# A change to a kernel

A Trainium2 kernel in Tile for eight cores. Each change is traced through the code before it is run; then its result is given, and at the end why.

## The inputs

From the reference program:

~~~python
kernel_name = 'mk_adj_resnorm_d2_adj_256_068f74'
~~~

The reference program's inputs, by name, type and shape, before any split over the cores:

~~~text
x: bfloat16 [2708, 256]
adj: bfloat16 [2708, 2708]
L0_gnn_W1: bfloat16 [64, 256]
L0_gnn_W2: bfloat16 [64, 64]
L0_gnn_W3: bfloat16 [64, 256]
L0_gnn_U1: bfloat16 [2, 256, 256]
L0_gnn_U2: bfloat16 [2, 256, 256]
L0_gnn_ln_g: bfloat16 [256]
L0_gnn_ln_b: bfloat16 [256]
L1_gnn_W: bfloat16 [4, 256, 64]
L1_gnn_a: bfloat16 [4, 128, 1]
~~~

## The kernel

This version passes the check below. Parts that the changes do not touch are left out, as marked.

~~~python
import math
import concourse.bass as bass
import concourse.tile as tile
from concourse import mybir
from concourse.masks import make_identity
N = 2708
D = 256
B = 113
NB = 24
RPC = 3 * B
NP = NB * B
DUP = 21 * B
TAIL0 = N - RPC
H = 4
FO = 64
CH = 452
NCH = 6
F32 = mybir.dt.float32
I32 = mybir.dt.int32
BF16 = mybir.dt.bfloat16
ALU = mybir.AluOpType
AF = mybir.ActivationFunctionType
AX = mybir.AxisListType
GROUPS = [list(range(8))]
XW = 260
SC = 256.0
NIT2 = 10
NITF = 24
GUARD = 1e-25
BIG = 1.0e9
MAGIC = 12582912.0
WW = 268
IW = RPC + 1
L = 40
QN = NP // 4
def input_shard_spec():
    return {}
def blk_row(jt):
    return jt * B if jt < 21 else TAIL0 + (jt - 21) * B
def gather(tc, dst, src, pattern):
    with tc.collective(replica_groups=GROUPS, shared_outs=[dst], sems=1) as cc:
        (recv,) = cc.sems
        inc = cc.remote_dma_broadcast_einops(dst, src, remote_sem=recv, repeat=pattern)
        cc.wait_inc(recv, inc, acquire=[dst])
def kernel(tc, ins, outs):
    nc = tc.nc
    out = outs[0]
    x, adj = ins["x"], ins["adj"]
    W1, W2, W3 = ins["L0_gnn_W1"], ins["L0_gnn_W2"], ins["L0_gnn_W3"]
    U1, U2 = ins["L0_gnn_U1"], ins["L0_gnn_U2"]
    lng, lnb = ins["L0_gnn_ln_g"], ins["L0_gnn_ln_b"]
    GW, GA = ins["L1_gnn_W"], ins["L1_gnn_a"]
    pid = nc.partition_id()
    s0 = nc.s_assert_within(pid * RPC - ((pid + 1) >> 3) * 4, 0, TAIL0, skip_runtime_bounds_check_because="pid is in 0..7")
    from contextlib import ExitStack
    with ExitStack() as es:
        cp = es.enter_context(tc.sbuf_pool(name="const", bufs=1))
        wk = es.enter_context(tc.sbuf_pool(name="work", bufs=2))
        ps = es.enter_context(tc.psum_pool(name="ps", bufs=1))
        def mm_tile(shape, dtype=F32):
            return ps.tile(shape, dtype, tag="mm", bufs=4, name="mm")
        def acc_tile(shape, dtype=F32):
            return ps.tile(shape, dtype, tag="acc", bufs=3, name="acc")
        def bg_tile(shape, dtype=F32):
            return ps.tile(shape, dtype, tag="bg", bufs=1, name="bg")
        cnt = [0]
        def evac(dst, src):
            cnt[0] += 1
            if cnt[0] % 2:
                nc.vector.tensor_copy(dst, src)
            else:
                nc.scalar.copy(dst, src)
        nc.scalar.preload_act_table_set("natural_log_exp_and_others")
        ident = cp.tile([128, 128], BF16, name="ident")
        make_identity(nc, ident[:])
        identf = cp.tile([128, 128], F32, name="identf")
        make_identity(nc, identf[:])
        ones_b = cp.tile([128, 128], BF16, name="ones_b")
        nc.gpsimd.memset(ones_b[:], 1.0)
        w3 = cp.tile([64, D], BF16, name="w3")
        xr = cp.tile([128, NB, XW], BF16, tag="xr", name="xr")
        xo = cp.tile([128, 3, XW], BF16, name="xo")
        w1 = cp.tile([64, D], BF16, name="w1")
        w2 = cp.tile([64, 64], BF16, name="w2")
# ... lines 85 to 94 left out
        ar = cp.tile([128, 3, N], BF16, tag="ar", name="ar")
        for it in range(3):
            nc.sync.dma_start(out=ar[:B, it, :], in_=adj[bass.ds(s0 + it * B, B), :])
        u = cp.tile([128, 4, 2, D], BF16, tag="u", name="u")
# ... lines 99 to 101 left out
        g_b = cp.tile([128, D], BF16, name="g_b")
        b_b = cp.tile([128, D], BF16, name="b_b")
        nc.sync.dma_start(out=g_b[:], in_=lng[:].unsqueeze(0).to_broadcast([128, D]))
        nc.sync.dma_start(out=b_b[:], in_=lnb[:].unsqueeze(0).to_broadcast([128, D]))
        gw = cp.tile([128, 2, H, FO], BF16, name="gw")
        for h in range(H):
            nc.sync.dma_start(out=gw[:, :, h, :], in_=GW[h].rearrange("(t p) o -> p t o", p=128))
        ga = cp.tile([128, H, 128], BF16, name="ga")
        nc.sync.dma_start(out=ga[:], in_=GA.rearrange("h a o -> (h a o)").unsqueeze(0).to_broadcast([128, H * 128]).rearrange("p (h a) -> p h a", h=H))
        w3t = cp.tile([128, 2, 128], BF16, name="w3t")
# ... lines 112 to 116 left out
        w2t = cp.tile([64, 64], BF16, name="w2t")
# ... lines 118 to 120 left out
        mth = cp.tile([128, 2, 128], BF16, name="mth")
        mtl = cp.tile([128, 2, 128], BF16, name="mtl")
        for hf in range(2):
            pm = mm_tile([128, 64])
            nc.tensor.matmul(pm[:], lhsT=w1[:, hf * 128 : hf * 128 + 128], rhs=w2t[:], start=True, stop=True)
            nc.vector.tensor_copy(mth[:, hf, 0:64], pm[:])
            nc.vector.tensor_copy(mth[:, hf, 64:128], pm[:])
            nc.vector.tensor_tensor(mtl[:, hf, 0:64], pm[:], mth[:, hf, 0:64], ALU.subtract)
            nc.vector.tensor_copy(mtl[:, hf, 64:128], mtl[:, hf, 0:64])
        at = cp.tile([128, NB, IW], BF16, name="at")
        nc.gpsimd.memset(at[:, :, RPC:IW], 0.0)
        xt = cp.tile([128, 2, NP], BF16, tag="xt", name="xt")
        xot = cp.tile([128, 2, RPC], BF16, name="xot")
        def own_t(dst, src, alloc=mm_tile):
            for hf in range(2):
                pt = alloc([128, 3, B + 1], BF16)
                for it in range(3):
                    nc.tensor.transpose(pt[:, it, 0:B], src[:B, it, hf * 128 : hf * 128 + 128], ident[:B, :B])
                evac(dst[:, hf, 0:RPC].rearrange("p (k b) -> p k b", k=3), pt[:, :, 0:B])
        def x_t(t4):
            for hf in range(2):
                pt = mm_tile([128, 4, B + 1], BF16)
                for k in range(4):
                    nc.tensor.transpose(pt[:, k, 0:B], xr[:B, t4 * 4 + k, hf * 128 : hf * 128 + 128], ident[:B, :B])
                evac(xt[:, hf, t4 * 4 * B : (t4 + 1) * 4 * B].rearrange("p (k b) -> p k b", k=4), pt[:, :, 0:B])
        def adj_t(jt):
            pt = bg_tile([128, 3, B + 1], BF16)
            r = blk_row(jt)
            for it in range(3):
                nc.tensor.transpose(pt[:B, it, 0:B], ar[:B, it, r : r + B], ident[:B, :B])
            nc.scalar.copy(at[:B, jt, 0:RPC].rearrange("p (k b) -> p k b", k=3), pt[:B, :, 0:B])
            if jt == 21:
                nc.gpsimd.memset(at[0:4, 21, :], 0.0)
        kp = cp.tile([128, NP], BF16, tag="kp", name="kp")
        k2 = cp.tile([128, NP], BF16, name="k2")
# ... lines 156 to 158 left out
        q1 = cp.tile([128, IW], BF16, name="q1")
        q2 = cp.tile([128, IW], BF16, name="q2")
# ... lines 161 to 163 left out
        rinv = cp.tile([128, 3], F32, name="rinv")
        def r_step(src, own, dst, n):
            for it in range(3):
                pa = (acc_tile if n == 0 else bg_tile)([128, D + 1])
                for jt in range(NB):
                    nc.tensor.matmul(pa[:B], lhsT=at[:B, jt, it * B : (it + 1) * B], rhs=src[:B, jt, 0 : D + 1], start=jt == 0, stop=False)
                    yield
                nc.tensor.matmul(pa[:B], lhsT=ident[:B, :B], rhs=own[:B, it, 0 : D + 1], start=False, stop=True)
                if n == 0:
                    with tc.issue_after(k2_ins.ins):
                        nc.vector.reciprocal(rinv[:B, it : it + 1], pa[:B, D : D + 1])
                nc.scalar.activation(dst[:B, it, 0:D], pa[:B, 0:D], AF.Copy, scale=rinv[:B, it : it + 1])
        def take(slots, n, ins):
            with tc.issue_after(ins.ins):
                for _ in range(n):
                    next(slots, None)
        def q_split(pq):
            nc.scalar.activation(q1[:, 0:RPC], pq[:], AF.Copy, scale=SC)
            nc.vector.scalar_tensor_tensor(q2[0:64, 0:RPC], pq[0:64, :], SC, q1[0:64, 0:RPC], ALU.mult, ALU.subtract)
        junk = cp.tile([128, NP], BF16, name="junk")
# ... lines 184 to 186 left out
        ngm_ins = []
        ax_ins = []
        def logits(pl, np_, lq1, lq2, cs):
            nc.tensor.matmul(pl[:np_], lhsT=lq1, rhs=kp[:, cs], start=True, stop=False)
            return nc.tensor.matmul(pl[:np_], lhsT=lq2, rhs=k2[0:97, cs], start=False, stop=True)
        def split3(dst, src, np_):
            nc.vector.tensor_copy(dst[0], src)
            nc.vector.tensor_tensor(dst[1], src, dst[0], ALU.subtract)
            nc.vector.tensor_tensor(src, src, dst[0], ALU.subtract)
            nc.vector.tensor_tensor(dst[2], src, dst[1], ALU.subtract)
        def solve_groups(q1s, q2s, vals, nthr, slots):
            es_ = cp.tile([128, 2, QN], F32, tag="esel", name="esel")
            def sm(name, w):
                return wk.tile([128, 2] if w is None else [128, 2, w], F32, name=name)
            def b2(v, w):
                return v.unsqueeze(2).to_broadcast([128, 2, w])
            negm, negc, lr = sm("negm2", None), sm("negc2", None), sm("lr", None)
            nc.vector.tensor_scalar(negm[:], vals[:, :, 0], -1.0 / SC, None, ALU.mult)
            for g in range(2):
                for c in range(2):
                    pl = mm_tile([128, RPC])
                    for k in range(4):
                        ks = slice(k * QN + c * RPC, k * QN + (c + 1) * RPC)
                        ls = slice(k * 128, (k + 1) * 128)
                        nc.tensor.matmul(pl[:], lhsT=q1s[:, g, ls], rhs=kp[:, ks], start=k == 0, stop=False)
                        nc.tensor.matmul(pl[:], lhsT=q2s[0:97, g, ls], rhs=k2[0:97, ks], start=False, stop=k == 3)
                    nc.scalar.activation(es_[:, g, c * RPC : (c + 1) * RPC], pl[:], AF.Exp, bias=negm[:, g : g + 1], scale=1.0 / SC)
            nc.vector.tensor_scalar(negc[:], vals[:, :, 1], -1.0, None, ALU.mult)
            nc.vector.tensor_tensor(lr[:], vals[:, :, 3], vals[:, :, 2], ALU.subtract)
            lnt, tt = sm("lnt", NIT2 + 1), sm("tt", NIT2 + 1)
            sg, step = sm("sg", NIT2), sm("step", NIT2)
            nc.vector.tensor_tensor(lnt[:, :, 0], vals[:, :, 3], vals[:, :, 2], ALU.add)
            nc.vector.tensor_scalar(lnt[:, :, 0], lnt[:, :, 0], 0.5, None, ALU.mult)
            nc.scalar.activation(tt[:, :, 0], lnt[:, :, 0], AF.Exp)
            nc.vector.tensor_tensor(step[:], cst[:], b2(lr[:], NIT2), ALU.mult)
            gh = sm("gh2", NIT2)
            gg = acc_tile([128, 2, NIT2])
            for k in range(NIT2):
                for g in range(2):
                    kk = slice(k, k + 1)
                    nc.vector.scalar_tensor_tensor(junk[:, g * QN : (g + 1) * QN], es_[:, g], tt[:, g, kk], es_[:, g], ALU.is_gt, ALU.mult, accum_out=gh[:, g, kk])
                    comb = nc.tensor.matmul(gg[:, g, kk], lhsT=pair[:, :], rhs=gh[:, g, kk], start=True, stop=True)
                    take(slots, 3, comb)
                    nc.scalar.activation(sg[:, g, kk], gg[:, g, kk], AF.Sign, bias=negc[:, g : g + 1])
                    nc.scalar.activation(tt[:, g, k + 1 : k + 2], sg[:, g, kk], AF.Exp, scale=step[:, g, kk], bias=lnt[:, g, kk])
                    nc.gpsimd.tensor_scalar(lnt[:, g, k + 1 : k + 2], sg[:, g, kk], step[:, g, kk], lnt[:, g, kk], ALU.mult, ALU.add)
            bl, w_ = sm("bl", NIT2), sm("w_", NIT2)
            lo, hi, d, r, g_, n_, rd, tau = (sm(n, None) for n in ("slo", "shi", "sd", "sr", "sg_", "sn", "srd", "stau"))
            nc.vector.reciprocal(r[:], tt[:, :, NIT2])
            nc.vector.tensor_tensor(bl[:], gg[:], b2(vals[:, :, 1], NIT2), ALU.is_lt)
            nc.vector.scalar_tensor_tensor(w_[:], bl[:], BIG, gg[:], ALU.mult, ALU.add)
            nc.vector.tensor_tensor(bl[:], bl[:], gg[:], ALU.mult)
            nc.vector.tensor_reduce(lo[:], w_[:], AX.X, ALU.min)
            nc.vector.tensor_reduce(hi[:], bl[:], AX.X, ALU.max)
            nc.vector.tensor_tensor(d[:], lo[:], hi[:], ALU.subtract)
            nc.vector.tensor_tensor(n_[:], vals[:, :, 1], hi[:], ALU.subtract)
            nc.vector.tensor_tensor(g_[:], d[:], r[:], ALU.mult)
            nc.vector.tensor_scalar(rd[:], d[:], 1e-30, None, ALU.max)
            nc.vector.reciprocal(rd[:], rd[:])
            nc.vector.tensor_scalar(g_[:], g_[:], MAGIC, None, ALU.add)
            nc.vector.tensor_tensor(n_[:], n_[:], rd[:], ALU.mult)
            nc.vector.tensor_scalar(g_[:], g_[:], MAGIC, 1.0, ALU.subtract, ALU.max)
            nc.vector.tensor_tensor(n_[:], n_[:], g_[:], ALU.mult)
            nc.vector.reciprocal(r[:], g_[:])
            nc.vector.tensor_scalar(n_[:], n_[:], 0.45, 1.0, ALU.add, ALU.max)
            nc.vector.tensor_tensor(tau[:], d[:], r[:], ALU.mult)
            nc.vector.tensor_tensor(n_[:], n_[:], g_[:], ALU.min)
            nc.vector.tensor_scalar(tau[:], tau[:], 1e-30, None, ALU.max)
            nc.vector.tensor_scalar(n_[:], n_[:], MAGIC, None, ALU.add)
            nc.scalar.activation(tau[:], tau[:], AF.Ln)
            nc.vector.scalar_tensor_tensor(n_[:], n_[:], -MAGIC, r[:], ALU.add, ALU.mult)
            nc.vector.tensor_tensor(n_[:], n_[:], vals[:, :, 0], ALU.subtract)
            nc.vector.scalar_tensor_tensor(nthr, tau[:], -SC, n_[:], ALU.mult, ALU.add)
        def ranges(mx, cc_, zs, tau, tl, emx):
            V = wk.tile([128, 3, 4], F32, name="V")
            lo_, hi_ = (wk.tile([128, 3], F32, name=n) for n in ("lo_", "hi_"))
            nc.vector.tensor_scalar(lo_[:B], zs[:B], 0.0979 / N, None, ALU.mult)
            nc.vector.scalar_tensor_tensor(lo_[:B], tl[:B], 0.98, lo_[:B], ALU.mult, ALU.max)
            nc.vector.tensor_scalar(hi_[:B], tau[:B], 0.0, None, ALU.is_gt)
# ... lines 266 to 272 left out
        def count(fl, limit):
            pc = mm_tile([128, 1])
            for it in range(3):
                nc.tensor.matmul(pc[0:1], lhsT=fl[:B, it : it + 1], rhs=ones_b[:B, 0:1], start=it == 0, stop=it == 2)
            ci = wk.tile([1, 1], I32, name="ci")
            nc.vector.tensor_scalar(ci[:], pc[0:1], limit + 0.5, None, ALU.is_gt)
            return nc.values_load(ci[0:1, 0:1], min_val=0, max_val=1, skip_runtime_bounds_check_because="the result of a comparison")
        def solve_full(mx, cc_, zs, tau, tl, emx, res, nthr):
            V = ranges(mx, cc_, zs, tau, tl, emx)
            es_ = cp.tile([128, NP], F32, tag="aa", name="esf")
            def sm(name):
                return wk.tile([128, 3], F32, name="f" + name)
            negm, lnt, lr, t, a_, G, lo, hi, w_, g, r, n_ = (sm(n) for n in ("negm", "lnt", "lr", "t", "a_", "G", "lo", "hi", "w_", "g", "r", "n_"))
            c = V[:B, :, 1]
            nc.vector.tensor_scalar(negm[:B], V[:B, :, 0], -1.0 / SC, None, ALU.mult)
            nc.vector.tensor_tensor(lr[:B], V[:B, :, 3], V[:B, :, 2], ALU.subtract)
            nc.vector.tensor_tensor(lnt[:B], V[:B, :, 3], V[:B, :, 2], ALU.add)
            nc.vector.tensor_scalar(lnt[:B], lnt[:B], 0.5, None, ALU.mult)
            nc.scalar.activation(t[:B], lnt[:B], AF.Exp)
            nc.vector.memset(lo[:B], BIG)
            nc.vector.memset(hi[:B], 0.0)
            with tc.For_i(0, NITF, 1):
                for it in range(3):
                    ts = slice(it * B, (it + 1) * B)
                    for ch in range(NCH):
                        pl = mm_tile([128, CH])
                        cs = slice(ch * CH, (ch + 1) * CH)
                        logits(pl, B, q1[:, ts], q2[0:97, ts], cs)
                        nc.scalar.activation(es_[:B, cs], pl[:B], AF.Exp, bias=negm[:B, it : it + 1], scale=1.0 / SC)
                    nc.vector.scalar_tensor_tensor(junk[:B], es_[:B], t[:B, it : it + 1], es_[:B], ALU.is_gt, ALU.mult, accum_out=G[:B, it : it + 1])
                nc.vector.tensor_tensor(a_[:B], G[:B], c, ALU.is_lt)
                nc.vector.scalar_tensor_tensor(w_[:B], a_[:B], BIG, G[:B], ALU.mult, ALU.add)
                nc.vector.tensor_tensor(lo[:B], lo[:B], w_[:B], ALU.min)
                nc.vector.tensor_tensor(w_[:B], a_[:B], G[:B], ALU.mult)
                nc.vector.tensor_tensor(hi[:B], hi[:B], w_[:B], ALU.max)
                nc.vector.tensor_scalar(lr[:B], lr[:B], 0.5, None, ALU.mult)
                nc.vector.tensor_scalar(a_[:B], a_[:B], -1.0, 0.5, ALU.mult, ALU.add)
                nc.vector.tensor_tensor(a_[:B], a_[:B], lr[:B], ALU.mult)
                nc.vector.tensor_tensor(lnt[:B], lnt[:B], a_[:B], ALU.add)
                nc.scalar.activation(t[:B], lnt[:B], AF.Exp)
            nc.vector.tensor_tensor(lo[:B], lo[:B], hi[:B], ALU.subtract)
            nc.vector.tensor_tensor(n_[:B], c, hi[:B], ALU.subtract)
# ... lines 315 to 320 left out
            nc.vector.tensor_scalar(lo[:B], lo[:B], 1e-30, None, ALU.max)
            nc.vector.reciprocal(w_[:B], lo[:B])
            nc.vector.tensor_tensor(n_[:B], n_[:B], w_[:B], ALU.mult)
            nc.vector.tensor_scalar(n_[:B], n_[:B], 0.45, 1.0, ALU.add, ALU.max)
            nc.vector.tensor_tensor(n_[:B], n_[:B], g[:B], ALU.min)
            nc.vector.tensor_scalar(n_[:B], n_[:B], MAGIC, None, ALU.add)
            nc.vector.scalar_tensor_tensor(n_[:B], n_[:B], -MAGIC, r[:B], ALU.add, ALU.mult)
# ... lines 328 to 334 left out
        def select_rows(fl, flf, mx, cc_, zs, tau, tl, emx, slots2):
            flc = wk.tile([128, 3], BF16, name="flc")
# ... lines 337 to 339 left out
            pp_ = mm_tile([128, 3])
            nc.tensor.matmul(pp_[:B], lhsT=triu[:B, :B], rhs=fl[:B, :], start=True, stop=False)
            pp_ins = nc.tensor.matmul(pp_[:B], lhsT=ones_b[:B, :B], rhs=flc[:B, :], start=False, stop=True)
            take(slots2, 6, pp_ins)
            pos = wk.tile([128, 3], F32, name="pos")
            nc.vector.tensor_copy(pos[:B], pp_[:B])
            oh = wk.tile([128, 3, 256], BF16, name="oh")
# ... lines 347 to 349 left out
            V = ranges(mx, cc_, zs, tau, tl, emx)
            V3 = wk.tile([128, 3, 3, 4], BF16, name="V3")
            split3([V3[:B, :, k, :] for k in range(3)], V[:B], B)
            vals = wk.tile([128, 2, 4], F32, name="vals")
# ... lines 354 to 361 left out
            for g in range(2):
                take(slots2, 3, pq_ins)
                pv = mm_tile([128, 12])
                for it in range(3):
                    nc.tensor.matmul(pv[:], lhsT=oh[:B, it, g * 128 : (g + 1) * 128], rhs=V3[:B, it].rearrange("p a b -> p (a b)"), start=it == 0, stop=it == 2)
                nc.vector.tensor_reduce(vals[:, g], pv[:].rearrange("p (a b) -> p b a", a=3), AX.X, ALU.add)
            return oh, q1s, q2s, vals
        def attention(srcx, dst, dstl, step, slots, mid, slots2=None, between=None):
            nc.vector.memset(q2[64:67, :], 0.0)
            qrow = None
            if step == 1:
                qrow = cp.tile([128, 3, 192], BF16, name="qrow")
                qrow_.append(qrow)
            def q_row(it, ins):
                with tc.issue_after(ins.ins):
                    pt = bg_tile([128, 192], BF16)
                    nc.tensor.transpose(pt[:B, 0:128], q1[:, it * B : (it + 1) * B], ident[:])
                    nc.tensor.transpose(pt[:B, 128:192], q2[0:64, it * B : (it + 1) * B], ident[:64, :64])
                    nc.scalar.copy(qrow[:B, it, :], pt[:B])
            cand = cp.tile([128, 3, 12, 8], F32, tag="cand", name="cand")
            ngm = cp.tile([128, 3, NCH], F32, tag="ngm", name="ngm")
            S = cp.tile([128, 3, L + 1], F32, tag="S", name="S")
            ES = cp.tile([128, 3, L + 1], F32, tag="ES", name="ES")
            cs_ = cp.tile([128, 3, L], F32, tag="cs_", name="cs_")
            zc = cp.tile([128, 3, NCH], F32, tag="zc", name="zc")
            zf = cp.tile([128, 3, NCH], F32, tag="zf", name="zf")
            negm = cp.tile([128, 3], F32, tag="negm", name="negm")
            zs = cp.tile([128, 3], F32, tag="zs", name="zs")
            def row_list(it):
                cv = cand[:B, it].rearrange("p a b -> p (a b)")
                nc.vector.max(S[:B, it, 0:8], cv)
                nc.vector.tensor_scalar(negm[:B, it : it + 1], S[:B, it, 0:1], -1.0 / SC, None, ALU.mult)
                nc.scalar.activation(zf[:B, it], ngm[:B, it], AF.Exp, bias=negm[:B, it : it + 1], scale=-1.0)
                nc.vector.tensor_reduce(S[:B, it, L : L + 1], cand[:B, it, :, 7], AX.X, ALU.max)
                for rr in range(1, L // 8):
                    nc.vector.match_replace(cv, S[:B, it, 8 * rr - 8 : 8 * rr], cv, -1e30)
                    nc.vector.max(S[:B, it, 8 * rr : 8 * rr + 8], cv)
                nc.scalar.activation(ES[:B, it], S[:B, it], AF.Exp, bias=negm[:B, it : it + 1], scale=1.0 / SC)
                nc.vector.scalar_tensor_tensor(zf[:B, it], zc[:B, it], 1.0, zf[:B, it], ALU.mult, ALU.mult, accum_out=zs[:B, it : it + 1])
                nc.vector.tensor_tensor_scan(cs_[:B, it], ones32[:B], ES[:B, it, 0:L], 0.0, ALU.mult, ALU.add)
            for it in range(3):
                ts = slice(it * B, (it + 1) * B)
                for c in range(NCH):
# ... lines 405 to 408 left out
                    ngm_last = nc.gpsimd.tensor_scalar(ngm[:B, it, c : c + 1], cand[:B, it, 2 * c, 0:1], cand[:B, it, 2 * c + 1, 0:1], -1.0 / SC, ALU.max, ALU.mult)
                    nc.scalar.activation(junk[:B, c * CH : (c + 1) * CH], pl[:B], AF.Exp, bias=ngm[:B, it, c : c + 1], scale=1.0 / SC, accum_out=zc[:B, it, c : c + 1])
                    take(slots, (1, 3 - it // 2)[step], last)
                    if step == 1 and it == 2 and c < 3:
                        q_row(c, last)
                row_list(it)
# ... lines 415 to 418 left out
            def small(name, w=None):
                return wk.tile([128, 3] if w is None else [128, 3, w], F32, name=name)
            def bc(v, w):
                return v[:B].unsqueeze(2).to_broadcast([B, 3, w])
# ... lines 423 to 433 left out
            res = small("res")
            nc.vector.tensor_tensor(res[:B], emx[:B], tl[:B], ALU.is_lt)
            thr = cp.tile([128, 3, 3], BF16, tag="thr", name="thr")
            fl = wk.tile([128, 3], BF16, name="fl")
            nc.vector.tensor_tensor(fl[:B], emx[:B], tl[:B], ALU.is_ge)
            cond = count(fl, 64 * step)
            if step == 1:
                flf = small("flf")
                nc.vector.tensor_tensor(flf[:B], emx[:B], tl[:B], ALU.is_ge)
                sel = select_rows(fl, flf, mx, cc_, zs, tau, tl, emx, slots2)
            nc.vector.tensor_tensor(w2_[:B], cs_[:B], E32, ALU.subtract)
            nc.vector.tensor_tensor(w2_[:B], w2_[:B], bc(cc_, L), ALU.is_lt)
            nc.vector.tensor_reduce(K[:B], w2_[:B], AX.X, ALU.add)
            nc.vector.tensor_scalar(th[:B], tau[:B], 1.0 + 1e-4, None, ALU.mult)
# ... lines 448 to 462 left out
            nc.vector.tensor_tensor(nthr[:B], nthr[:B], mx[:B], ALU.subtract)
            if step == 0:
                with tc.If(cond, preferred_fallthrough_block=True):
                    solve_full(mx, cc_, zs, tau, tl, emx, res, nthr)
            ptt = acc_tile([128, RPC])
            if step == 1:
                nc.vector.tensor_tensor(nthr[:B], nthr[:B], res[:B], ALU.mult)
                oh, q1s_, q2s_, vals = sel
                nths = wk.tile([128, 2], F32, name="nths")
                solve_groups(q1s_, q2s_, vals, nths[:], slots2)
                oht = wk.tile([32, 2, 3, B + 1], BF16, name="oht")
                for g in range(2):
# ... lines 475 to 478 left out
                between()
                with tc.If(cond, preferred_fallthrough_block=True):
                    solve_full(mx, cc_, zs, tau, tl, emx, res, nthr)
                    nc.vector.memset(nths[:], 0.0)
                ths = wk.tile([32, 2, 3], BF16, name="ths")
                split3([ths[:, :, k] for k in range(3)], nths[0:32], 32)
            split3([thr[:B, :, k] for k in range(3)], nthr[:B], B)
            for it in range(3):
                ts = slice(it * B, (it + 1) * B)
                nc.tensor.matmul(ptt[0:3, ts], lhsT=thr[:B, it, :], rhs=ident[:B, :B], start=True, stop=step == 0)
                if step == 1:
                    for g in range(2):
                        nc.tensor.matmul(ptt[0:3, ts], lhsT=ths[:, g], rhs=oht[:, g, it, 0:B], start=False, stop=g == 1)
            thr_ins.append(nc.vector.tensor_copy(q2[64:67, 0:RPC], ptt[0:3, 0:RPC]))
            aa = cp.tile([128, NB, IW], BF16, tag="aa", name="aa")
            for jt in range(NB):
                pl = mm_tile([128, IW])
                js = slice(jt * B, (jt + 1) * B)
                nc.tensor.matmul(pl[:B], lhsT=kp[:, js], rhs=q1[:, :], start=True, stop=False)
                nc.tensor.matmul(pl[:B], lhsT=k2[0:97, js], rhs=q2[0:97, :], start=False, stop=True)
                et = wk.tile([128, IW], BF16, name="et", bufs=3)
                nc.scalar.activation(et[:B], pl[:B], AF.Exp, scale=1.0 / SC)
                nc.vector.scalar_tensor_tensor(aa[:B, jt, :], pl[:B], 1.0, et[:B], ALU.min, ALU.mult)
                if jt % 2:
                    nc.vector.tensor_scalar(aa[:B, jt - 1 : jt + 1, :], aa[:B, jt - 1 : jt + 1, :], 0.0, None, ALU.max)
            for it in range(3):
                pa = acc_tile([128, D + 1])
                for jt in range(NB):
                    last = nc.tensor.matmul(pa[:B], lhsT=aa[:B, jt, it * B : (it + 1) * B], rhs=srcx[:B, jt, 0 : D + 1], start=jt == 0, stop=jt == NB - 1)
                rd = wk.tile([128, 1], F32, name="rd")
                nc.vector.reciprocal(rd[:B], pa[:B, D : D + 1])
                if step == 0:
                    nc.scalar.activation(dst[:B, it, 0:D], pa[:B, 0:D], AF.Copy, scale=rd[:B, :])
                    nc.vector.scalar_tensor_tensor(dstl[:B, it, :], pa[:B, 0:D], rd[:B, :], dst[:B, it, 0:D], ALU.mult, ALU.subtract)
                else:
                    nc.vector.tensor_scalar(dst[:B, it, :], pa[:B, 0:D], rd[:B, :], None, ALU.mult)
            ax_ins.append(last)
        ones32 = cp.tile([128, L], F32, name="ones32")
        nc.gpsimd.memset(ones32[:], 1.0)
        for c in range(NCH):
# ... lines 519 to 526 left out
            if c == 2:
                own_t(xot, xo)
                pq = mm_tile([128, RPC])
                for hf in range(2):
                    nc.tensor.matmul(pq[:], lhsT=mth[:, hf, :], rhs=xot[:, hf, :], start=hf == 0, stop=False)
                    nc.tensor.matmul(pq[:], lhsT=mtl[:, hf, :], rhs=xot[:, hf, :], start=False, stop=hf == 1)
                q_split(pq)
        xa1 = cp.tile([128, 3, XW], BF16, name="xa1")
        xa1l = cp.tile([128, 3, D], BF16, name="xa1l")
        nc.gpsimd.memset(xa1[:], 1.0)
        def adj_slots():
            for jt in range(NB):
                adj_t(jt)
                yield
        def drain(slots):
            for _ in slots:
                pass
        slots0 = adj_slots()
        ut = cp.tile([128, 4, 2, D], BF16, name="ut")
        def u_t():
            for m in range(4):
                for hf in range(2):
                    pt = acc_tile([128, D], BF16)
                    for oh in range(2):
                        nc.tensor.transpose(pt[:, oh * 128 : oh * 128 + 128], u[:, m, oh, hf * 128 : hf * 128 + 128], ident[:])
                    nc.scalar.copy(ut[:, m, hf, :], pt[:])
        def mid0():
            with tc.issue_after(row_ins[0].ins):
                drain(slots0)
            with tc.issue_after(ngm_ins[0].ins):
                late_set_up()
        late = {}
        def late_set_up():
            iot = cp.tile([128, 256], BF16, name="iot")
            nc.gpsimd.iota(iot[:], pattern=[[32, 2], [0, 4], [1, 32]], base=0, channel_multiplier=0, allow_small_or_imprecise_dtypes=True)
            triu = cp.tile([128, 128], BF16, name="triu")
            nc.gpsimd.memset(triu[:], 1.0)
            nc.gpsimd.affine_select(out=triu[:], in_=triu[:], compare_op=ALU.is_gt, fill=0.0, base=0, pattern=[[1, 128]], channel_multiplier=-1)
            cst = cp.tile([128, 2, NIT2], F32, name="cst")
            for k in range(NIT2):
                nc.gpsimd.memset(cst[:, :, k : k + 1], 1.0 / 2 ** (k + 2))
            pair = cp.tile([128, 128], F32, name="pair")
            nc.gpsimd.memset(pair[:], 0.0)
            for k in range(-96, 97, 32):
                nc.gpsimd.affine_select(out=pair[:], in_=pair[:], compare_op=ALU.not_equal, fill=1.0, base=k, pattern=[[1, 128]], channel_multiplier=-1)
            q1s = cp.tile([128, 2, 640], BF16, name="q1s")
            q2s = cp.tile([128, 2, 640], BF16, name="q2s")
            nc.gpsimd.memset(q1s[:], 0.0)
            nc.gpsimd.memset(q2s[:], 0.0)
            q1v = q1s[:].rearrange("p g (k c) -> p g k c", k=4)[:, :, :, 0:32]
            q2v = q2s[:].rearrange("p g (k c) -> p g k c", k=4)[:, :, :, 0:32]
            nc.gpsimd.memset(q2v[96:97], 1.0)
            xb = cp.tile([128, 3, D], F32, name="xb")
            for it in range(3):
                nc.gpsimd.tensor_tensor(xb[:B, it, :], xo[:B, it, 0:D], b_b[:B], ALU.add)
            wa = cp.tile([128, 2, 2, H], F32, name="wa")
            wprod = cp.tile([128, 4, H, FO], F32, tag="u2", name="wprod")
            for hf in range(2):
                for sd in range(2):
                    nc.gpsimd.tensor_tensor(wprod[:, 2 * hf + sd], gw[:, hf], ga[:, :, sd * FO : (sd + 1) * FO], ALU.mult)
            late.update(iot=iot, triu=triu, cst=cst, pair=pair, q1s=q1s, q2s=q2s, q1v=q1v, q2v=q2v, xb=xb, wa=wa, wprod=wprod)
        attention(xr, xa1, xa1l, 0, slots0, mid0)
        iot, triu, cst, pair, q1s, q2s, q1v, q2v, xb, wa, wprod = (late[n] for n in ("iot", "triu", "cst", "pair", "q1s", "q2s", "q1v", "q2v", "xb", "wa", "wprod"))
        maskt = cp.tile([128, NB, IW], BF16, tag="ar", name="maskt")
        for t in range(0, NB, 4):
            nc.gpsimd.tensor_scalar(maskt[:B, t : t + 4], at[:B, t : t + 4], 0.0, 0.5, ALU.is_equal, ALU.is_lt)
        xa1t = cp.tile([128, 2, RPC], BF16, name="xa1t")
        xa1lt = cp.tile([128, 2, RPC], BF16, name="xa1lt")
        own_t(xa1t, xa1)
        own_t(xa1lt, xa1l)
        pk = mm_tile([128, RPC])
        for i, (hf, s) in enumerate([(0, xa1t), (1, xa1t), (0, xa1lt), (1, xa1lt)]):
            nc.tensor.matmul(pk[:], lhsT=w3t[:, hf, :], rhs=s[:, hf, :], start=i == 0, stop=i == 3)
        kown = cp.tile([128, RPC], BF16, name="kown")
# ... lines 601 to 611 left out
        xf1 = cp.tile([128, 3, XW], BF16, name="xf1")
# ... lines 613 to 615 left out
        with tc.issue_after(kown_ins.ins):
# ... lines 617 to 619 left out
            NW = H * FO + 16
            wcat = cp.tile([128, 2, NW], BF16, name="wcat")
# ... lines 622 to 625 left out
        xf1t = cp.tile([128, 2, RPC], BF16, name="xf1t")
        xf = cp.tile([128, NB, XW], BF16, tag="xt", name="xf")
        xaf = cp.tile([128, NB, XW], BF16, tag="xr", name="xaf")
        def mid1():
            with tc.issue_after(row_ins[1].ins):
                drain(slots1)
                u_t()
            gather(tc, xf[:].rearrange("p (r t) f -> p r t f", r=8), xf1[:], "R p t f -> S p R t f")
            gather(tc, xaf[:].rearrange("p (r t) f -> p r t f", r=8), xa1[:], "R p t f -> S p R t f")
            own_t(xf1t, xf1, bg_tile)
        xf2t = cp.tile([128, 2, RPC], BF16, name="xf2t")
        xf2 = cp.tile([128, 3, D], BF16, name="xf2")
        slots2 = r_step(xf, xf1, xf2, 1)
        def between():
            drain(slots2)
            own_t(xf2t, xf2, bg_tile)
        xa2 = cp.tile([128, 3, D], BF16, name="xa2")
        attention(xaf, xa2, None, 1, slots1, mid1, slots2, between)
        xa2t = cp.tile([128, 2, RPC], BF16, name="xa2t")
        own_t(xa2t, xa2)
        hacc = []
        for it in range(3):
            pz = acc_tile([128, D])
            hacc.append(pz)
            nc.tensor.matmul(pz[:B], lhsT=ident[:B, :B], rhs=xo[:B, it, 0:D], start=True, stop=False)
            for m, srct in enumerate((xf1t, xa1t, xf2t, xa2t)):
                for hf in range(2):
                    nc.tensor.matmul(pz[:B], lhsT=srct[:, hf, it * B : (it + 1) * B], rhs=ut[:, 2 * (m // 2) + m % 2, hf, :], start=False, stop=m + hf == 4)
        eps = cp.tile([128, 1], F32, name="eps")
        nc.vector.memset(eps[:], 1e-5)
        y = cp.tile([128, 3, D], F32, name="y")
        def moments(src):
            st = wk.tile([128, 3, 6], F32, name="st")
            mv = wk.tile([128, 3, 2], F32, name="mv")
            rs = wk.tile([128, 3], F32, name="rs")
            for it in range(3):
                nc.vector.bn_stats(st[:B, it, :], src(it))
            for it in range(3):
                nc.vector.bn_aggr(mv[:B, it, :], st[:B, it, :])
            nc.scalar.activation(rs[:B], mv[:B, :, 1], AF.Ln, bias=eps[:B, :])
            nc.scalar.activation(rs[:B], rs[:B], AF.Exp, scale=-0.5)
            return mv, rs
        mv, rs = moments(lambda it: hacc[it][:B])
        for it in range(3):
            nc.vector.scalar_tensor_tensor(y[:B, it, :], hacc[it][:B], mv[:B, it, 0:1], g_b[:B], ALU.subtract, ALU.mult)
        for it in range(3):
            nc.vector.scalar_tensor_tensor(y[:B, it, :], y[:B, it, :], rs[:B, it : it + 1], xb[:B, it, :], ALU.mult, ALU.add)
        mv, rs = moments(lambda it: y[:B, it, :])
        x1b = cp.tile([128, 3, D], BF16, name="x1b")
        for it in range(3):
            nc.vector.tensor_scalar(x1b[:B, it, :], y[:B, it, :], mv[:B, it, 0:1], rs[:B, it : it + 1], ALU.subtract, ALU.mult)
        x1 = cp.tile([128, 3, D], F32, tag="hacc", name="x1")
        x1t = cp.tile([128, 2, IW], BF16, name="x1t")
        nc.gpsimd.memset(x1t[:, :, RPC:IW], 0.0)
        own_t(x1t, x1b)
        for it in range(3):
            nc.vector.tensor_scalar(x1[:B, it, :], y[:B, it, :], mv[:B, it, 0:1], rs[:B, it : it + 1], ALU.subtract, ALU.mult)
        sp = cp.tile([128, 3, 8], BF16, name="sp")
        nc.gpsimd.memset(sp[:], 0.0)
        ws = cp.tile([128, 3, H, FO + 1], BF16, name="ws")
        nc.gpsimd.memset(ws[:], 1.0)
        sown = cp.tile([128, 3, 8], F32, name="sown")
        pws = []
        for it in range(3):
            pw = acc_tile([128, NW])
            pws.append(pw)
            for hf in range(2):
# ... lines 693 to 697 left out
        sg_ = cp.tile([128, NB, 8], BF16, name="sgath")
        gather(tc, sg_[:].rearrange("p (r t) f -> p r t f", r=8), sp[:], "R p t f -> S p R t f")
        whf = cp.tile([128, 3, H, FO + 1], F32, name="whf")
# ... lines 701 to 704 left out
        wg = cp.tile([128, NB, H, FO + 1], BF16, tag="xt", name="wg")
        gather(tc, wg[:].rearrange("p (r t) h f -> p r t (h f)", r=8), ws[:].rearrange("p t h f -> p t (h f)"), "R p t f -> S p R t f")
        for it in range(3):
            nc.vector.tensor_copy(whf[:B, it, :, 0:FO], pws[it][:B, 0:256].rearrange("p (h o) -> p h o", h=H))
        sj = cp.tile([128, NB, H], F32, name="sj")
        nc.vector.tensor_tensor(sj[:B], sg_[:B, :, 0:4], sg_[:B, :, 4:8], ALU.add)
        smx = cp.tile([128, H], F32, name="smx")
# ... lines 712 to 714 left out
        smr = cp.tile([H, 1], F32, name="smr")
        nc.vector.tensor_reduce(smr[:], pt[0:H, 0:B], AX.X, ALU.max)
        smd = cp.tile([H, 128], F32, name="smd")
        nc.vector.tensor_copy(smd[:], smr[:, 0:1].to_broadcast([H, 128]))
        pb = mm_tile([128, H])
        nc.tensor.matmul(pb[:], lhsT=smd[:, :], rhs=identf[0:H, 0:H], start=True, stop=True)
        sbc = cp.tile([128, H], F32, name="sbc")
        nc.vector.tensor_copy(sbc[:], pb[:])
        sh = cp.tile([128, NB, H], F32, name="sh")
        nc.vector.tensor_tensor(sh[:B], sj[:B], sbc[:B, 0:4].unsqueeze(1).to_broadcast([B, NB, H]), ALU.subtract)
        vj = cp.tile([128, NB, H], F32, name="vj")
        dj = cp.tile([128, NB, H], F32, name="dj")
        nc.scalar.activation(vj[:B], sh[:B], AF.Exp, scale=0.8)
        nc.scalar.activation(dj[:B], sh[:B], AF.Exp, scale=0.2)
        dv = cp.tile([128, NB, H], F32, name="dv")
        nd = cp.tile([128, NB, H], F32, name="nd")
        nc.scalar.activation(dv[:B], sh[:B], AF.Exp)
        nc.vector.tensor_scalar(nd[:B], dv[:B], -1.0, None, ALU.mult)
        ACT_G = [(3, g) for g in range(6)] + [(2, g) for g in range(6)]
        DVE_G = [(0, g) for g in range(6)] + [(1, g) for g in range(6)]
        rb = {}
        for h in (3, 0, 1, 2):
# ... lines 737 to 746 left out
            rt = wk.tile([128, IW], F32, name="rt")
            nc.vector.tensor_scalar(rt[:B], pr[:B], sbc[:B, h : h + 1], 0.0, ALU.add, ALU.max)
            rb[h] = cp.tile([128, IW], BF16, name="rb%d" % h)
            nc.scalar.activation(rb[h][:B], rt[:B], AF.Exp, scale=-0.8)
        cw = cp.tile([128, 48, FO + 1], BF16, tag="kp2", name="cw")
        tout = cp.tile([128, H, IW], F32, tag="xr", name="tout")
        ring = cp.tile([128, 8, 4, IW], BF16, tag="aa", name="ring")
# ... lines 754 to 756 left out
        def acc(h, lhsT, rhs):
            if h not in po:
                po[h] = acc_tile([128, IW])
            done[h] += 1
            nc.tensor.matmul(po[h][: FO + 1], lhsT=lhsT, rhs=rhs, start=done[h] == 1, stop=done[h] == total[h])
            if done[h] == total[h]:
                evac(tout[: FO + 1, h, :], po[h][: FO + 1])
        def dve_group(n, h, g):
            qq, pp = ring[:, n % 2], ring[:, 2 + n % 2]
            for k in range(4):
                jt = g * 4 + k
                nc.vector.tensor_scalar(qq[:B, k], rb[h][:B], vj[:B, jt, h : h + 1], dj[:B, jt, h : h + 1], ALU.max, ALU.mult)
            nc.vector.tensor_tensor(pp[:B], qq[:B], maskt[:B, g * 4 : g * 4 + 4], ALU.mult)
            for k in range(4):
                acc(h, wg[:B, g * 4 + k, h, :], pp[:B, k, :])
        def act_group(n, h, g):
            rm, pp = ring[:, 4 + n % 2], ring[:, 6 + n % 2]
            c0 = 24 * (3 - h) + 4 * g
            cw_ins = nc.vector.tensor_tensor(cw[:B, c0 : c0 + 4], wg[:B, 4 * g : 4 * g + 4, h], dv[:B, 4 * g : 4 * g + 4, h].unsqueeze(2).to_broadcast([B, 4, FO + 1]), ALU.mult)
            (nc.vector if n in (4, 9) else nc.gpsimd).tensor_tensor(rm[:B], maskt[:B, g * 4 : g * 4 + 4], rb[h][:B].unsqueeze(1).to_broadcast([B, 4, IW]), ALU.mult)
            for k in range(4):
                jt = g * 4 + k
                nc.scalar.activation(pp[:B, k], rm[:B, k], AF.Relu, scale=dj[:B, jt, h : h + 1], bias=nd[:B, jt, h : h + 1])
                acc(h, cw[:B, jt + 24 * (3 - h), :], maskt[:B, jt, :])
                acc(h, wg[:B, jt, h, :], pp[:B, k, :])
            return cw_ins
# ... lines 783 to 792 left out
        dg = cp.tile([128, 3], BF16, name="dg")
        for it in range(3):
# ... lines 795 to 798 left out
        dz = cp.tile([128, 3], F32, name="dz")
        nc.vector.tensor_scalar(dz[:B], dg[:B], 0.0, None, ALU.is_equal)
        so = cp.tile([128, 3, H], F32, name="so")
        vo = cp.tile([128, 3, H], F32, name="vo")
        do_ = cp.tile([128, 3, H], F32, name="do_")
        ro = cp.tile([128, 3, H], F32, name="ro")
        bc3 = sbc[:B, 0:4].unsqueeze(1).to_broadcast([B, 3, H])
        nc.vector.tensor_tensor(so[:B], sown[:B, :, 4:8], bc3, ALU.subtract)
        nc.scalar.activation(vo[:B], so[:B], AF.Exp, scale=0.8)
        nc.scalar.activation(do_[:B], so[:B], AF.Exp, scale=0.2)
        nc.vector.tensor_tensor(ro[:B], sown[:B, :, 0:4], bc3, ALU.add)
        nc.vector.tensor_scalar(ro[:B], ro[:B], -0.8, 0.0, ALU.mult, ALU.min)
        nc.scalar.activation(ro[:B], ro[:B], AF.Exp)
        nc.vector.tensor_tensor(ro[:B], ro[:B], vo[:B], ALU.max)
        nc.vector.tensor_tensor(ro[:B], ro[:B], do_[:B], ALU.mult)
        gf = wk.tile([128, 3, H], BF16, name="gf")
        nc.vector.tensor_scalar(gf[:B], ro[:B], GUARD, None, ALU.is_lt)
        gs = wk.tile([128, 3], BF16, name="gs")
        nc.vector.tensor_reduce(gs[:B], gf[:B], AX.X, ALU.max)
        cond = count(gs, 0)
        def own_terms():
            for it in range(3):
                nc.vector.tensor_scalar(rz[:B, it, :], ro[:B, it, :], dz[:B, it : it + 1], None, ALU.mult)
            nc.vector.tensor_tensor(whd[:B], whf[:B], rz[:B].unsqueeze(3).to_broadcast([B, 3, H, FO + 1]), ALU.mult)
        rz = cp.tile([128, 3, H], F32, name="rz")
        whd = cp.tile([128, 3, H, FO + 1], F32, name="whd")
        own_terms()
        def gat_exact():
            fb = cp.tile([128, 2, NP], F32, tag="aa", name="fb")
            def leaky(dst, src):
                nc.vector.scalar_tensor_tensor(dst, src, 0.2, src, ALU.mult, ALU.max)
            sr, mr, tr, ac = (fb[:, 0, k * IW : k * IW + RPC] for k in range(4))
            pe_ = cp.tile([128, IW], BF16, name="pe_")
            sjh = cp.tile([128, NB], F32, name="sjh")
            o3 = cp.tile([128, 4, 3], F32, name="o3")
            g4 = cp.tile([128, 4], F32, name="g4")
            wg4 = cp.tile([128, 4, FO + 1], BF16, name="wg4")
            src, dst_, mj, ea = (o3[:B, k] for k in range(4))
            with tc.For_i(0, H, 1) as h:
# ... lines 838 to 840 left out
                for g in range(6):
                    pr = mm_tile([128, 4, B])
                    for k in range(4):
                        nc.tensor.matmul(pr[:B, k], lhsT=sjh[:B, 4 * g + k : 4 * g + k + 1].to_broadcast([B, B]), rhs=identf[:B, :B], start=True, stop=True)
                    nc.scalar.copy(fb[:B, 0, 4 * g * B : (4 * g + 4) * B], pr[:B].rearrange("p k b -> p (k b)"))
                for it in range(3):
# ... lines 847 to 856 left out
                nc.vector.tensor_tensor(ea, dst_, ea, ALU.subtract)
                nc.scalar.activation(ea, ea, AF.Exp)
                nc.vector.tensor_copy(ro[:B, :, bass.ds(h, 1)], ea.unsqueeze(2))
                for a, b in ((src, sr), (mj, mr)):
                    pr = mm_tile([128, 3, B])
                    for it in range(3):
                        nc.tensor.matmul(pr[:B, it], lhsT=a[:, it : it + 1].to_broadcast([B, B]), rhs=identf[:B, :B], start=True, stop=True)
                    nc.vector.tensor_copy(b[:B], pr[:B].rearrange("p k b -> p (k b)"))
                nc.vector.tensor_tensor(mr[:B], mr[:B], sr[:B], ALU.add)
                leaky(mr[:B], mr[:B])
                nc.vector.memset(ac, 0.0)
                with tc.For_i(0, NB, 4) as jt:
# ... lines 869 to 871 left out
                    nc.vector.tensor_copy(wg4[:B], wg[:B, bass.ds(jt, 4), bass.ds(h, 1), :].rearrange("p t h f -> p t (h f)"))
                    po_ = acc_tile([128, RPC])
                    for k in range(4):
                        nc.vector.tensor_scalar(tr[:B], sr[:B], g4[:B, k : k + 1], None, ALU.add)
                        leaky(tr[:B], tr[:B])
                        nc.vector.tensor_tensor(tr[:B], tr[:B], mr[:B], ALU.subtract)
                        nc.vector.tensor_scalar(tr[:B], tr[:B], 0.0, None, ALU.min)
                        nc.scalar.activation(pe_[:B, 0:RPC], tr[:B], AF.Exp)
                        nc.vector.tensor_tensor(pe_[:B, 0:RPC], pe_[:B, 0:RPC], m4[:B, k, 0:RPC], ALU.mult)
                        nc.tensor.matmul(po_[: FO + 1], lhsT=wg4[:B, k], rhs=pe_[:B, 0:RPC], start=k == 0, stop=k == 3)
                    nc.vector.tensor_tensor(ac[: FO + 1], ac[: FO + 1], po_[: FO + 1], ALU.add)
                nc.vector.tensor_copy(tout[: FO + 1, bass.ds(h, 1), 0:RPC], ac[: FO + 1].unsqueeze(1))
            own_terms()
        with tc.If(cond, preferred_fallthrough_block=True):
            gat_exact()
        y2 = cp.tile([128, 3, D], F32, name="y2")
        x2 = cp.tile([128, 3, D], BF16, name="x2")
        nc.gpsimd.memset(x2[:], 0.0)
        xg = cp.tile([128, 3, 8, D], BF16, tag="xt", name="xg")
        for it in range(3):
# ... lines 892 to 895 left out
            rd4 = wk.tile([128, H], F32, name="rd4")
# ... lines 897 to 899 left out
            st = wk.tile([128, 6], F32, name="st1")
            mv = wk.tile([128, 2], F32, name="mv1")
            rs = wk.tile([128, 1], F32, name="rs1")
            nc.vector.bn_stats(st[:B], y2[:B, it, :])
            nc.vector.bn_aggr(mv[:B], st[:B])
            nc.scalar.activation(rs[:B], mv[:B, 1:2], AF.Ln, bias=eps[:B, :])
            nc.scalar.activation(rs[:B], rs[:B], AF.Exp, scale=-0.5)
            nc.vector.tensor_scalar(x2[:B, it, :], y2[:B, it, :], mv[:B, 0:1], rs[:B, :], ALU.subtract, ALU.mult)
            gather(tc, xg[:, it], x2[:, it], "R p f -> S p R f")
# ... lines 909 to 916 left out
~~~

## The check

Each version is built for the chip and then run in the instruction-level simulator with its race detector on. The run must end, and the outputs must be finite and agree with the reference within bounds. A version can fail by a data race, a semaphore race, a deadlock, NaN or inf, wrong values, a read of memory that it has not written, or a refusal by the build. The simulator fills memory that was never written with NaN and refuses most reads of bytes that still belong to an earlier tile. Tile gives a tile its slot at its first write; tiles of one tag take their slots in the order in which the code first writes them, while other ready work may be reordered; a deadlock over slots is found when the kernel is built.

## Change 1, to the kernel above

~~~diff
--- before.py
+++ after.py
@@ -28,6 +28,7 @@
 NITF = 24
 GUARD = 1e-25
 BIG = 1.0e9
+HUGE = 2.0**100
 MAGIC = 12582912.0
 WW = 268
 IW = RPC + 1
@@ -211,31 +212,36 @@
                         nc.tensor.matmul(pl[:], lhsT=q1s[:, g, ls], rhs=kp[:, ks], start=k == 0, stop=False)
                         nc.tensor.matmul(pl[:], lhsT=q2s[0:97, g, ls], rhs=k2[0:97, ks], start=False, stop=k == 3)
                     nc.scalar.activation(es_[:, g, c * RPC : (c + 1) * RPC], pl[:], AF.Exp, bias=negm[:, g : g + 1], scale=1.0 / SC)
-            nc.vector.tensor_scalar(negc[:], vals[:, :, 1], -1.0, None, ALU.mult)
+            nc.vector.tensor_scalar(negc[:], vals[:, :, 1], -0.25, None, ALU.mult)
+            gg = acc_tile([128, 2, NIT2])
+            nc.tensor.matmul(gg[:], lhsT=pair[:, :], rhs=b2(negc[:], NIT2), start=True, stop=False, skip_group_check=True)
             nc.vector.tensor_tensor(lr[:], vals[:, :, 3], vals[:, :, 2], ALU.subtract)
-            lnt, tt = sm("lnt", NIT2 + 1), sm("tt", NIT2 + 1)
-            sg, step = sm("sg", NIT2), sm("step", NIT2)
-            nc.vector.tensor_tensor(lnt[:, :, 0], vals[:, :, 3], vals[:, :, 2], ALU.add)
-            nc.vector.tensor_scalar(lnt[:, :, 0], lnt[:, :, 0], 0.5, None, ALU.mult)
-            nc.scalar.activation(tt[:, :, 0], lnt[:, :, 0], AF.Exp)
-            nc.vector.tensor_tensor(step[:], cst[:], b2(lr[:], NIT2), ALU.mult)
+            lnm, tt = sm("lnm", None), sm("tt", NIT2 + 1)
+            ratio, tlh = (wk.tile([128, 2, NIT2, 2], F32, name=n) for n in ("ratio", "tlh"))
+            nc.vector.tensor_tensor(ratio[:].rearrange("p g k s -> p g (k s)"), cst[:], b2(lr[:], 2 * NIT2), ALU.mult)
+            nc.vector.tensor_tensor(lnm[:], vals[:, :, 3], vals[:, :, 2], ALU.add)
+            nc.scalar.activation(tt[:, :, 0], lnm[:], AF.Exp, scale=0.5)
+            nc.scalar.activation(ratio[:], ratio[:], AF.Exp)
+            for g in range(2):
+                nc.scalar.activation(tlh[:, g, 0], ratio[:, g, 0], AF.Copy, scale=tt[:, g, 0:1])
             gh = sm("gh2", NIT2)
-            gg = acc_tile([128, 2, NIT2])
             for k in range(NIT2):
                 for g in range(2):
                     kk = slice(k, k + 1)
                     nc.vector.scalar_tensor_tensor(junk[:, g * QN : (g + 1) * QN], es_[:, g], tt[:, g, kk], es_[:, g], ALU.is_gt, ALU.mult, accum_out=gh[:, g, kk])
-                    comb = nc.tensor.matmul(gg[:, g, kk], lhsT=pair[:, :], rhs=gh[:, g, kk], start=True, stop=True)
+                    comb = nc.tensor.matmul(gg[:, g, kk], lhsT=pair[:, :], rhs=gh[:, g, kk], start=False, stop=True, skip_group_check=True)
                     take(slots, 3, comb)
-                    nc.scalar.activation(sg[:, g, kk], gg[:, g, kk], AF.Sign, bias=negc[:, g : g + 1])
-                    nc.scalar.activation(tt[:, g, k + 1 : k + 2], sg[:, g, kk], AF.Exp, scale=step[:, g, kk], bias=lnt[:, g, kk])
-                    nc.gpsimd.tensor_scalar(lnt[:, g, k + 1 : k + 2], sg[:, g, kk], step[:, g, kk], lnt[:, g, kk], ALU.mult, ALU.add)
+                    nc.gpsimd.tensor_scalar(tt[:, g, k + 1 : k + 2], gg[:, g, kk], tlh[:, g, k, 0:1], tlh[:, g, k, 1:2], ALU.max, ALU.min)
+                    if k + 1 < NIT2:
+                        nc.scalar.activation(tlh[:, g, k + 1], ratio[:, g, k + 1], AF.Copy, scale=tt[:, g, k + 1 : k + 2])
             bl, w_ = sm("bl", NIT2), sm("w_", NIT2)
             lo, hi, d, r, g_, n_, rd, tau = (sm(n, None) for n in ("slo", "shi", "sd", "sr", "sg_", "sn", "srd", "stau"))
             nc.vector.reciprocal(r[:], tt[:, :, NIT2])
-            nc.vector.tensor_tensor(bl[:], gg[:], b2(vals[:, :, 1], NIT2), ALU.is_lt)
-            nc.vector.scalar_tensor_tensor(w_[:], bl[:], BIG, gg[:], ALU.mult, ALU.add)
-            nc.vector.tensor_tensor(bl[:], bl[:], gg[:], ALU.mult)
+            G = sm("G2", NIT2)
+            nc.vector.tensor_scalar(bl[:], gg[:], 0.0, None, ALU.is_lt)
+            nc.vector.scalar_tensor_tensor(G[:], gg[:], 1.0 / HUGE, b2(vals[:, :, 1], NIT2), ALU.mult, ALU.add)
+            nc.vector.scalar_tensor_tensor(w_[:], bl[:], BIG, G[:], ALU.mult, ALU.add)
+            nc.vector.tensor_tensor(bl[:], bl[:], G[:], ALU.mult)
             nc.vector.tensor_reduce(lo[:], w_[:], AX.X, ALU.min)
             nc.vector.tensor_reduce(hi[:], bl[:], AX.X, ALU.max)
             nc.vector.tensor_tensor(d[:], lo[:], hi[:], ALU.subtract)
@@ -562,13 +568,13 @@
             triu = cp.tile([128, 128], BF16, name="triu")
             nc.gpsimd.memset(triu[:], 1.0)
             nc.gpsimd.affine_select(out=triu[:], in_=triu[:], compare_op=ALU.is_gt, fill=0.0, base=0, pattern=[[1, 128]], channel_multiplier=-1)
-            cst = cp.tile([128, 2, NIT2], F32, name="cst")
-            for k in range(NIT2):
-                nc.gpsimd.memset(cst[:, :, k : k + 1], 1.0 / 2 ** (k + 2))
+            cst = cp.tile([128, 2, 2 * NIT2], F32, name="cst")
+            for k in range(2 * NIT2):
+                nc.gpsimd.memset(cst[:, :, k : k + 1], (2 * (k % 2) - 1) / 2 ** (k // 2 + 2))
             pair = cp.tile([128, 128], F32, name="pair")
             nc.gpsimd.memset(pair[:], 0.0)
             for k in range(-96, 97, 32):
-                nc.gpsimd.affine_select(out=pair[:], in_=pair[:], compare_op=ALU.not_equal, fill=1.0, base=k, pattern=[[1, 128]], channel_multiplier=-1)
+                nc.gpsimd.affine_select(out=pair[:], in_=pair[:], compare_op=ALU.not_equal, fill=HUGE, base=k, pattern=[[1, 128]], channel_multiplier=-1)
             q1s = cp.tile([128, 2, 640], BF16, name="q1s")
             q2s = cp.tile([128, 2, 640], BF16, name="q2s")
             nc.gpsimd.memset(q1s[:], 0.0)
~~~

### Trace

1. The diff, hunk by hunk.
 - Constants: `HUGE = 2.0**100` is added.
 - `solve_groups`, set-up: `negc` becomes -0.25 times column 1 of `vals`. The `gg` tile (PSUM, tag `acc`, shape [128, 2, 10] fp32) moves up, and a matmul of `pair` with `b2(negc[:], NIT2)` opens it. `lnt`, `sg` and `step` go; `lnm`, `ratio` and `tlh` (SBUF, pool `work`) come.
 - `solve_groups`, loop: the counting matmul accumulates with `start=False`. The Sign, Exp and GpSimd trio is replaced by one `nc.gpsimd.tensor_scalar` writing `tt`, plus a ScalarE Copy writing `tlh`.
 - `solve_groups`, tail: `bl`, the new `G`, and `w_` are derived from the shifted `gg`.
 - `late_set_up`: `cst` widens to [128, 2, 20] with alternating signs, and `pair` is filled with `HUGE`.

2. `cst` and `ratio`. For k = 0 and 1 the fill is -1/4 and +1/4. For k = 10 and 11, `k // 2 + 2` is 7, so -1/128 and +1/128. For k = 18 and 19 it is ∓1/2048. The old `cst` at step 0 was 1/4 and at step 9 was 1/2048, so the steps match. `ratio` is [128, 2, 10, 2], viewed as [128, 2, 20] for the product with `b2(lr[:], 2 * NIT2)`; the shapes agree. Index [g, k, 0] is the down step and [g, k, 1] the up step. After the Exp these are factors below and above one.

3. New names: is each written before it is read? `lnm` is written by VectorE, then read by `nc.scalar.activation(tt[:, :, 0], lnm[:], AF.Exp, scale=0.5)`, which gives exp of the midpoint, as before. `tlh[:, g, 0]` is written from `ratio[:, g, 0]` and `tt[:, g, 0:1]` before the loop. Inside the loop, `tlh[:, g, k + 1]` is written at trip k for k = 0 to 8, and trip 9 skips it by `if k + 1 < NIT2`. Trip 9 reads `tlh[:, g, 9]`, written at trip 8. `tt[:, g, 10]` is written at trip 9 and read by `nc.vector.reciprocal(r[:], tt[:, :, NIT2])`. No index is read unwritten.

4. Accumulation in `gg`. Does the opening matmul leave a good base for 20 later partial writes? It writes [128, 20] fp32, 80 bytes per partition of one 2 KiB bank, with `start=True`. The Trainium skill's PSUM page says the first matmul of a group clears the written bits over the bank and the quadrants it writes, then sets them for its own columns. Each later `start=False` matmul on column [g, k] therefore adds to the base. No later `start=True` lands in this tile. Each column receives one base and one addition, so it holds `HUGE` times (count minus c): `pair` has ones at distances that are multiples of 32, hence four per column, and four times -0.25 c is -c. The old grouping gave each column its own start; now there is one start for all, which stays consistent.

5. Magnitudes. 2^100 leaves 2^28 of headroom before fp32 overflows, and both the sum of exponentials times values and c are far below that as the printed lines use them (es values are exponentials of differences from a maximum, over at most 2712 columns). The scale is a power of two, so `1.0 / HUGE` undoes it without extra rounding. The restore `G = gg / HUGE + c` loses only ordinary rounding. `BIG` of 1e9 is added only to the true G, so `w_` keeps its old meaning.

6. Tail operands. `nc.vector.scalar_tensor_tensor(G[:], gg[:], 1.0 / HUGE, b2(vals[:, :, 1], NIT2), ...)` has one PSUM tensor, `gg`, and one SBUF tensor, which keeps the limit of a single PSUM tensor input for a VectorE instruction. `bl` is `gg` below zero, the same test as G below c.

7. Slots of tag `acc`. `gg` is now first written before the loop rather than within it. `ptt` was named by a `tile()` call earlier in `attention`, but its first write is after `solve_groups` returns. Between those points the `mm` and `bg` tags serve the other work (`r_step` with n = 1 uses `bg_tile`). With three buffers, the earlier first write takes a slot slightly sooner and nothing printed needs a fourth.

8. The threshold update. The replaced lines read PSUM only on ScalarE: `nc.scalar.activation(sg[:, g, kk], gg[:, g, kk], AF.Sign, bias=negc[:, g : g + 1])`. The removed GpSimd line took `sg`, `step` and `lnt`, all SBUF tiles from `wk`. The new line is `nc.gpsimd.tensor_scalar(tt[:, g, k + 1 : k + 2], gg[:, g, kk], tlh[:, g, k, 0:1], tlh[:, g, k, 1:2], ALU.max, ALU.min)`. Where does its first input live? `gg = acc_tile([128, 2, NIT2])`, and `acc_tile` returns `ps.tile(shape, dtype, tag="acc", ...)`, where `ps` is `tc.psum_pool(name="ps", bufs=1)`. So the input is in PSUM, and the engine is named explicitly as GpSimd, so no choice of engine can move it elsewhere.

9. Is that operand legal? The Trainium skill's PSUM page states that GpSimd has no PSUM read or write port and that any GpSimd op with a PSUM operand fails the verifier with "GPSIMD Instructions cannot access PSUM". The first trip, k = 0 and g = 0, already creates such an instruction. All 20 trips do, and there is no condition around them: `solve_groups` is called for step 1 on every build. This is static, so data and schedule play no part.

10. Does any other GpSimd line of the kernel read PSUM, which would contradict this? `ngm_last` reads `cand`, an SBUF tile. The `maskt` and `act_group` lines read `at`, `maskt` and `rb`, all in SBUF. `late_set_up` touches only `cp` tiles. No printed precedent exists.

11. Remaining places. The clamp itself would be right in value: a positive `gg` of huge size is cut to the upper entry and a negative one to the lower. The ScalarE Copy with a [128, 1] scale has legal operands, as in `r_step`. The matmul `rhs` broadcast `b2(negc[:], NIT2)` has its steps within dims after the partition, with a zero last step for a source that may repeat.

12. Weighing. Arithmetic, accumulation bits, indices and slots all come out in order. The single fault is the GpSimd read of `gg` in PSUM. It is certain, present in the instruction stream itself, and met before any simulation step that could give values or races. The forecast is that the build refuses the kernel on that operand.

Verdict before the run: the build refuses it (chance of passing: 3 in 100).

### Result

The version was refused by the build.

~~~text
ValueError: I-1751 (InstTensorScalarPtr): ins[0], tensor 'acc_1732', is in PSUM, which the Pool engine (nc.gpsimd) cannot read or write, and the compiler refuses it. Issue this instruction on nc.vector or nc.scalar, or give it a tensor in SBUF
~~~

## Trying a fix

Steps 8 and 9 found this fault: ins[0], 'acc_1732', is the `gg` operand of the clamp that writes `tt`, placed on Pool. The repair needs a PSUM-reading engine with max and min, hence `nc.vector`; no other printed Pool line reads PSUM.

~~~diff
--- before.py
+++ after.py
@@ -232,5 +232,5 @@
                     comb = nc.tensor.matmul(gg[:, g, kk], lhsT=pair[:, :], rhs=gh[:, g, kk], start=False, stop=True, skip_group_check=True)
                     take(slots, 3, comb)
-                    nc.gpsimd.tensor_scalar(tt[:, g, k + 1 : k + 2], gg[:, g, kk], tlh[:, g, k, 0:1], tlh[:, g, k, 1:2], ALU.max, ALU.min)
+                    nc.vector.tensor_scalar(tt[:, g, k + 1 : k + 2], gg[:, g, kk], tlh[:, g, k, 0:1], tlh[:, g, k, 1:2], ALU.max, ALU.min)
                     if k + 1 < NIT2:
                         nc.scalar.activation(tlh[:, g, k + 1], ratio[:, g, k + 1], AF.Copy, scale=tt[:, g, k + 1 : k + 2])
~~~

VectorE may read `gg` in PSUM, the two bounds from `tlh` are fp32 [128, 1] scalars in SBUF, and `tt` is in SBUF, so the refusal should go. The operation and its values stay unchanged. What remains is what the refusal may have hidden: the space for `ratio`, `tlh`, `G2` and the wider `cst`, and the open accumulation in `gg` under the simulator. The tiles are small and each column gets one base and one addition, so passing is likely. Chance of passing: 88 in 100.

The patched version passed the check.

The run confirms that the moved clamp cures the fault for the check, and that nothing the refusal had hidden fails there; the patched version was not run on a chip. It adds no explicit order and keeps the merged clamp, the single-start accumulation and the `HUGE` scaling. It gives up the clamp's place on Pool: the clamp now shares VectorE's queue with the counting instructions.

## Why change 1 failed

The rule, from the Trainium skill's page on PSUM and enforced by the build, is that GpSimd can neither read nor write PSUM.

Before the change, ScalarE read `gg` in the Sign activation, and the GpSimd update took only `sg`, `step` and `lnt` from SBUF. The merge of these with the Exp activation put the PSUM read on the engine of the old update.

On a chip. The build refuses this version, so no program exists and nothing reaches a chip.

The trace in hindsight. The forecast was right. Steps 8 and 9 decided it, and 20 such instructions is the right count.

Step 4 is false in "`pair` has ones at distances that are multiples of 32": the changed fill is `HUGE`, 2^100, four per column. Its product, `HUGE` times count minus c, holds nonetheless.

Step 4 also takes c as equal across the four partitions of a group, and step 5 takes c as small; the making of `vals` runs through left-out lines of `ranges` and `select_rows`.

The patched version keeps the single-start accumulation, the `HUGE` scaling, `tlh` and the tail, and passes, so the check found no fault there in what steps 2 to 7 cover.

To carry over. When several instructions are merged into one, trace each operand of the merged instruction to its pool, and check that the engine named can reach that memory; GpSimd cannot take a PSUM tile.
